# A change to a kernel

A Trainium2 kernel in raw Bass. Each change is traced through the code before it is run; then its result is given, and at the end why.

## The kernel

This version passes the check below. Parts that the changes do not touch are left out, as marked.

~~~python
import concourse.bass as bass
from concourse import mybir
from contextlib import ExitStack
from math import ceil, sqrt
F32 = mybir.dt.float32
BF16 = mybir.dt.bfloat16
F16 = mybir.dt.float16
I32 = mybir.dt.int32
ALU = mybir.AluOpType
ACT = mybir.ActivationFunctionType
AX = mybir.AxisListType.X
P = 128
# ... lines 13 to 17 left out
NB = -(-N // P)
TAIL = N - (NB - 1) * P
W = 260
DW = D + 1
C = 35
WIN = C * P
SLOTS = NB * C
GRAN = 15
NP = 125
# ... lines 27 to 32 stand in the diff
SPB = C // SG
RB = 3
RANKS = -(-NB // RB)
PAIRS = -(-SLOTS // 2)
RK = 4
RP = R // RK
HT = H // P
HG = 30
HN = PER // HG
TC = -(-SLOTS // P)
TOP = N // 2 - 1
FFNS = -(-NB // 2)
LAST = 5 * (NB - 1)
# ... lines 46 to 65 left out
def visits(n):
    b, g = n // SPB, n % SPB
# ... lines 68 to 74 left out
ROOM = max(at + many for n in range(NB * SPB) for c, first, many, at in visits(n))
class Chain:
    def __init__(self, eng, sem):
        self.eng, self.sem, self.n = eng, sem, 0
# ... lines 79 to 82 left out
def program(nc, x, src, dst, etype, w1_0, w2_0, b_0, wf, bf, rel, msg_w, msg_b, upd_w, upd_b,
            gate_w, gate_b, wr, br, w1, b1, w2, b2, out):
    ctx = ExitStack()
    with ctx:
        def sb(name, shape, dt=F32):
            return ctx.enter_context(nc.sbuf_tensor(name, shape, dt))
        def sem(name):
            return ctx.enter_context(nc.semaphore(name))
        t1_d = nc.dram_tensor("t1_d", (NB * P, W), F32).ap()
        t2_d = nc.dram_tensor("t2_d", (NB * P, W), F32).ap()
        types_d = nc.dram_tensor("types_d", (RANKS * RB * C, P), F16).ap()
        relw_d = nc.dram_tensor("relw_d", (R, DW), F32).ap()
        acc_d = nc.dram_tensor("acc_d", (NB * P, W), F32).ap()
        X = sb("X", [P, NB, D])
        accf = sb("accf", [P, NB * W])
        work = sb("work", [P, 11604])
        srci = sb("srci", [P, SLOTS], I32)
        dstf = sb("dstf", [P, SLOTS])
        both = sb("both", [P, 12 * D])
        typ = sb("typ", [P, SLOTS + 1], F16)
        sel = both[:, 0:3 * SG * P].rearrange("p (h j e) -> p h j e", h=3, e=P)
        acc = accf[:, :].rearrange("p (b w) -> p b w", w=W)
        gath = work[:, 0:RG * W].rearrange("p (k w) -> p k w", w=W)
        o = RG * W
        types_w = work[:, o:o + SG * P].bitcast(F16).rearrange("p (h n) -> p h n", h=2)
# ... lines 108 to 115 stand in the diff
        o += 4 * RW
        good = work[:, o:o + RW]
        quarter = work[:, o + RW:o + 2 * RW]
        src_a = work[:, o + 2 * RW:o + 3 * RW].bitcast(I32)
        src_b = work[:, o + 3 * RW:o + 4 * RW].bitcast(I32)
        spot = work[:, o + 4 * RW:o + 5 * RW]
        o += 5 * RW
        spot_q = work[:, o:o + 2 * RW].rearrange("p (r w) -> p r w", r=2)
        o += 2 * RW
        spot_s = work[:, o:o + 2 * RW].rearrange("p (r w) -> p r w", r=2)
# ... lines 126 to 137 stand in the diff
        assert o + (NB * 3 * C + 1) // 2 <= 11604
        o = 0
        feat = accf[:, o:o + 2 * D]
        o += 2 * D
        feat_t = accf[:, o:o + 2 * D]
        o += 2 * D
        xhat = accf[:, o:o + D]
        o += D
        embed = accf[:, o:o + 2 * D].rearrange("p (r d) -> p r d", r=2)
        o += 2 * D
        ffn = accf[:, o:o + D]
        o += D
        ffn_t = accf[:, o:o + D]
        o += D
        row = accf[:, o:o + 2 * W].rearrange("p (r w) -> p r w", r=2)
        o += 2 * W
        typf = accf[:, o:o + SLOTS]
        o += SLOTS
        word = accf[:, o:o + RW].bitcast(I32)
        o += RW
# ... lines 158 to 163 stand in the diff
        u_edge = gath[0:NP, 3, :].bitcast(I32)[:, P:P + 3]
        u_dst = gath[0:NP, 3, :].bitcast(I32)[:, 0:NP]
        u_dstf, u_own = gath[0:NP, 4, 0:NP], gath[0:NP, 4, P:P + 1]
        src_n = work[0:NP, 0:PER].bitcast(I32)
        o = PER
        dst_n = work[0:NP, o:o + PER + 1].bitcast(I32)
        o += PER + 2
        hhi = work[0:NP, o:o + PER // 2].bitcast(BF16)
        o += PER // 2
        hlo = work[0:NP, o:o + PER // 2].bitcast(BF16)
        o += PER // 2
        ohlo = work[0:NP, o:o + HG * P].bitcast(BF16).rearrange("p (r l t) -> p r l t", r=2, l=P)
        o += HG * P
        ohhi = work[0:NP, o:o + HG * NB].bitcast(BF16).rearrange("p (r l t) -> p r l t", r=2, l=NB)
        lo_i = accf[0:NP, 0:PER].bitcast(I32)
        hi_i = accf[0:NP, PER:2 * PER].bitcast(I32)
        o = 2 * PER
        counted = accf[0:NP, o:o + HG * P // 2].bitcast(BF16).rearrange("p (l t) -> p l t", l=P)
        o += HG * P // 2
        wraw = accf[:, o:o + 3 * 2 * D].rearrange("p (m t i) -> p m t i", m=3, t=2)
        o += 3 * 2 * D
        cmp1 = accf[0:NP, o:o + (NB + 1) * GROUPS].rearrange("p (b g) -> p b g", g=GROUPS)
        typi = accf[:, o:o + SLOTS].bitcast(I32)
        descent = dstf[0:NP, 0:PER]
        rel_sb = sel[:, :, :, :].rearrange("p h j e -> p (h j e)")[:, 0:RK * DW].rearrange("p (k w) -> p k w", w=DW)
        dsti = dstf[:, :].bitcast(I32)
        o = RG * W + SG * P + ROOM * P
        f1 = work[:, o:o + 2 * H].rearrange("p (t n) -> p t n", t=2)
        o += 2 * H
        f2 = work[:, o:o + HT * D].rearrange("p (t n) -> p t n", t=HT)
        assert o + HT * D <= 11604
        late = typ[:, :].bitcast(F32)
        sums = late[:, 0:DW]
        turned = late[:, DW + 1:DW + 1 + D]
        hat = late[:, DW + 1 + D:DW + 1 + 2 * D]
        fed_out = accf[:, 0:NB * D].rearrange("p (b d) -> p b d", d=D)
        relb = sb("relb", [P, 3, RK, DW + 1], BF16)
# ... lines 201 to 208 left out
        iof = sb("iof", [P, P])
        iob = sb("iob", [P, P], BF16)
# ... lines 211 to 268 left out
        psE = ctx.enter_context(nc.psum_tensor("psE", [P, 4, 512], F32))
        psT = ctx.enter_context(nc.psum_tensor("psT", [P, 2, 512], F32))
        psY = ctx.enter_context(nc.psum_tensor("psY", [P, 2, 512], F32))
        psR = [psT[:, :, :], psY[:, :, :]]
        psA, psB = psE[:, 2, :], psE[:, 3, :]
# ... lines 274 to 306 left out
        s_sm = sem("s_sm")
# ... lines 308 to 314 left out
        s_feat_t = sem("s_feat_t")
        s_msg = sem("s_msg")
        s_embed = sem("s_embed")
# ... lines 318 to 322 left out
        s_ffn_t = sem("s_ffn_t")
        s_fed = sem("s_fed")
        s_var2 = sem("s_var2")
# ... lines 326 to 337 left out
        s_mm = sem("s_mm")
# ... lines 339 to 367 left out
        s_uzero = sem("s_uzero")
        s_uacc = sem("s_uacc")
        s_uto = sem("s_uto")
        s_uown = sem("s_uown")
        s_utile = sem("s_utile")
        s_usel = sem("s_usel")
        s_uprod = sem("s_uprod")
# ... lines 375 to 389 stand in the diff
            return 2 * q, min(2, SLOTS - 2 * q)
        def due(n, j):
            b = (n - j) // SPB
            return [b] if n >= j and (n - j) % SPB == 0 and b < NB else []
        def due3(n, j):
            return [r for r in range(RANKS) if n == SPB * (RB * r + blocks_of(r)) + j]
        def due2(n, j):
            return [(n - j) // (2 * SPB)] if n >= j and (n - j) % (2 * SPB) == 0 and (n - j) // (2 * SPB) < FFNS else []
        def pair_of(m):
            return range(2 * m, min(2 * m + 2, NB))
        def blocks_of(r):
            return min(RB, NB - RB * r)
        @block.sync
        def _(sp):
# ... lines 404 to 415 left out
            for c in range(NB // U):
                sp.load(firsts, start_i[0:1, U * c:U * c + U])
                for k in range(U):
                    b = U * c + k
                    first = sp.snap(firsts[k], min_val=0, max_val=E - WIN)
                    for a, t, done in ((dst, dsti, s_edst), (src, srci, s_esrc), (etype, typi, s_etyp)):
                        sp.dma_start(t[:, C * b:C * b + C],
                                     a[bass.ds(first, WIN)].rearrange("(p k) -> p k", k=C)).then_inc(done, 16)
            def table():
# ... lines 425 to 429 left out
            def load_old(layer, b):
                if b >= 1:
                    sp.wait_ge(s_mm, summed(layer * SLOTS + C * (b - 1) + MM))
                sp.dma_start(old[:, :], acc_d[P * b:P * b + P, :]).then_inc(s_old, 16)
            def store_row(b):
                sp.wait_ge(s_row, b + 1)
                sp.dma_start(t2_d[P * b:P * b + P, :], row[:, b % 2, :]).then_inc(s_rowd[b % 2], 16)
            def store_types(r):
                w = C * blocks_of(r)
                sp.wait_ge(s_typ_h, r + 1)
                sp.dma_start(types_d[RB * C * r:RB * C * r + w, :], types_h[0:w, r % 2, :]).then_inc(s_typd[r % 2], 16)
# ... lines 441 to 445 left out
            def unordered(layer):
                sp.load(any_drop, unsorted[0:1, layer:layer + 1])
                with sp.If_ne(any_drop, 0):
                    if layer == 1:
                        sp.wait_ge(s_uzero, 1)
                        sp.dma_start(acc_d.rearrange("(b p) w -> p b w", p=P),
                                     old[:, :].unsqueeze(1).broadcast_to([P, NB, W])).then_inc(s_uacc, 16)
                        sp.wait_ge(s_uacc, 16)
                    with sp.Fori(0, UT // SK) as i:
                        for k in range(SK):
                            e0 = (SK * i + k) * NP
                            for n, a in enumerate((src, dst, etype)):
                                sp.dma_start(u_edge[:, n:n + 1], a[bass.ds(e0, NP)].rearrange("(e o) -> e o", o=1),
                                             allow_slow_non_contiguous=True).then_inc(s_uload[k], 16)
                            sp.dma_start(u_dst, dst[bass.ds(e0, NP)].rearrange("(o e) -> o e", o=1).broadcast_to(
                                [NP, NP])).then_inc(s_uload[k], 16)
                            sp.wait_ge(s_uput[k], 16 * (layer * (UT // SK) + i) + 16)
                            sp.sem_inc(s_utile, 1)
            any_drop = sp.alloc_register("any_drop_sp")
            table()
            sp.wait_ge(s_relw, 1)
            sp.dma_start(relw_d.rearrange("(k p) d -> p k d", k=RK), rel_sb[0:RP, :, :]).then_inc(s_relwd, 16)
            sp.wait_ge(s_zerod, 16)
# ... lines 469 to 482 stand in the diff
            unordered(1)
            sp.dma_start(f1, w1.rearrange("(t p) n -> p t n", p=P)).then_inc(s_fw, 16)
            sp.dma_start(f2, w2.rearrange("(t p) n -> p t n", p=P)).then_inc(s_fw, 16)
            load_old(1, 0)
            load_types(0)
            load_types(1)
            for n in range(2, NB * SPB):
                if n % SPB == SPB - 1 and n // SPB + 1 < NB:
                    load_old(1, n // SPB + 1)
# ... lines 492 to 499 left out
        def _(pool):
            pool.memset(ident[:, :], 0.0).then_inc(s_pool, 1)
            pool.memset(ones[:, :], 1.0).then_inc(s_const, 1)
            pool.iota(iof[:, :], [[1, P]], base=0, channel_multiplier=0, allow_small_or_imprecise_dtypes=True).then_inc(s_const, 1)
            pool.iota(iob[:, :], [[1, P]], base=0, channel_multiplier=0, allow_small_or_imprecise_dtypes=True).then_inc(s_const, 1)
# ... lines 505 to 507 left out
            pool.iota(valid[:, :], [[P, NB]], base=0, channel_multiplier=1, allow_small_or_imprecise_dtypes=True).then_inc(s_const, 1)
            pool.iota(shift[:, :], [[-3, DIGITS]], base=3 * (DIGITS - 1), channel_multiplier=0).then_inc(s_const, 1)
            pool.iota(digit[:, :], [[1, TRIALS]], base=1, channel_multiplier=0).then_inc(s_const, 1)
            pool.iota(tid[:, :], [[RP, RK]], base=0, channel_multiplier=1, allow_small_or_imprecise_dtypes=True).then_inc(s_const, 1)
            pool.wait_ge(s_pool, 2)
            pool.affine_select(out=tri[:, :], in_=tri[:, :], compare_op=ALU.is_gt, fill=0.0, base=0,
                               pattern=[[1, P]], channel_multiplier=-1).then_inc(s_const, 1)
            pool.affine_select(out=ident[:, :], in_=ident[:, :], compare_op=ALU.not_equal, fill=1.0, base=0,
# ... lines 516 to 525 stand in the diff
                with pool.If_ne(any_drop, 0):
                    with pool.Fori(0, UT // SK) as i:
                        for k in range(SK):
                            n = layer * (UT // SK) + i
                            pool.wait_ge(s_uload[k], 64 * n + 64)
                            pool.sem_inc(s_turn, 1)
                            if layer == 0:
                                pool.wait_ge(s_td, 16 * (NB // 7))
# ... lines 534 to 536 left out
                            pool.indirect_dma_start(u_rows, None, table, bass.IndirectOffsetOnAxis(
                                ap=u_edge[:, 0:1], axis=0)).then_inc(s_urows[k], 16)
                            if layer == 1:
                                pool.wait_ge(s_relwd, 16)
                                pool.indirect_dma_start(u_rel[:, 0:DW], None, relw_d, bass.IndirectOffsetOnAxis(
                                    ap=u_edge[:, 2:3], axis=0)).then_inc(s_urows[k], 16)
                            pool.wait_ge(s_uto, layer * UT + SK * i + k + 1)
                            pool.sem_inc(s_turn, 1)
                            if layer == 0:
# ... lines 546 to 548 left out
                            pool.indirect_dma_start(u_old, None, acc_d, bass.IndirectOffsetOnAxis(
                                ap=u_edge[:, 1:2], axis=0)).then_inc(s_uold[k], 16)
                            pool.wait_ge(s_uadd, layer * UT + SK * i + k + 1)
                            pool.sem_inc(s_turn, 1)
                            if layer == 0:
# ... lines 554 to 556 left out
                            pool.indirect_dma_start(acc_d, bass.IndirectOffsetOnAxis(ap=u_edge[:, 1:2], axis=0),
                                                    u_old, None).then_inc(s_uput[k], 16)
                    for k in range(SK):
                        pool.wait_ge(s_uput[k], 16 * (layer + 1) * (UT // SK))
# ... lines 561 to 570 left out
        def _(pe):
            pe.wait_ge(s_const, 11)
            pe.wait_ge(s_cnt, 1)
            nc.tensor.matmul(psY[:, 1, 0:NB + 2], ones[0:NP, :], cnt[0:NP, :], start=True, stop=True).then_inc(s_lo, 1)
            for n in range(HN):
                pe.wait_ge(s_oh, n + 1)
                for t in range(HG):
                    ins = nc.tensor.matmul(psY[:, 0, 0:NB], ohlo[:, n % 2, :, t], ohhi[:, n % 2, :, t],
# ... lines 579 to 583 left out
                for m in range(3):
                    for it in range(2):
                        for ot in range(2):
                            ins = nc.tensor.transpose(psE[:, m, it * D + ot * P:it * D + ot * P + P],
# ... lines 588 to 591 left out
            def relations(q):
# ... lines 593 to 595 left out
                for n in range(n0, n0 + many):
# ... lines 597 to 599 left out
                    rows = psR[q % 2][:, n - n0, 0:DW]
                    for c, at in mine:
                        for part in range(3):
                            ins = nc.tensor.matmul(rows, oht[0:RP, g % 2, at, :], relb[0:RP, part, c, 0:DW],
                                                   start=((c, part) == (mine[0][0], 0)),
                                                   stop=((c, part) == (mine[-1][0], 2)))
                ins.then_inc(s_rel, 1)
            def aggregate(layer, n):
                b, k = n // C, n % C
                if k == 0:
                    if b >= 2:
                        pe.wait_ge(s_feat if layer == 0 else s_ev, b - 1)
                    pe.wait_ge(s_old, 16 * (layer * NB + b + 1))
                    nc.tensor.matmul(psE[:, b % 2, 0:DW], ident[:, :], old[:, 0:DW], start=True, stop=False)
# ... lines 614 to 625 stand in the diff
                w = blocks_of(r) * RK * C
                pe.wait_ge(s_rk, r + 1)
                marks = H4[:, :, :, :].rearrange("p b c k -> p (b c k)")[:, 0:w]
                nc.tensor.matmul(psT[:, 0, 0:w], trib[:, :], marks, start=True, stop=True)
                nc.tensor.matmul(psT[:, 1, 0:w], oneb[:, :], marks, start=True, stop=True).then_inc(s_rp, 1)
            def move(b, k):
                n = SPB * b + k // SG
                if k % SG == 0:
                    pe.wait_ge(s_tq, n + 1)
# ... lines 635 to 691 stand in the diff
                                           start=False, stop=(t == 1))
                ins.then_inc(s_fed, 1)
            def turn_types(r):
                w = C * blocks_of(r)
                pe.wait_ge(s_typf, r + 1)
                nc.tensor.transpose(psT[0:w, 0, 0:P], typf[:, RB * C * r:RB * C * r + w], ident[:, :]).then_inc(s_typ_tp, 1)
            def turn_sums(b):
                pe.wait_ge(s_ev, b + 1)
                if b >= 3 and b % 2 == 1:
                    pe.wait_ge(s_hid, 4 * ((b - 3) // 2) + 2)
                elif b >= 4:
                    pe.wait_ge(s_y, b - 3)
                elif b >= 1:
# ... lines 705 to 708 left out
            def mix(b):
# ... lines 710 to 713 left out
                elif b >= 4:
                    pe.wait_ge(s_y, b - 2)
                elif b >= 1:
# ... lines 717 to 757 left out
            def widen(m, part):
# ... lines 759 to 765 left out
                elif part == 2:
# ... lines 767 to 779 left out
            def narrow(b, half):
                m, q = b // 2, b % 2
                bank = (psA, psB)[q]
                if half == 0:
# ... lines 784 to 786 left out
                    elif b == NB - 2:
                        pe.wait_ge(s_score, NB)
                    elif q == 0:
# ... lines 790 to 798 left out
            def after_group(n):
                for m in due(n, 6):
                    turn_sums(m)
                for m in due(n, 12):
                    turn_normed(m)
                for m in due(n, 7):
                    mix(m)
                for m in due(n, 13):
                    scores(m)
                for m in due(n, 8):
                    turn_update(m)
                for m in due(n, 9):
# ... lines 811 to 825 left out
            def second_pass():
# ... lines 827 to 838 left out
                for n in range(told + 1, LAST + 14):
                    after_group(n)
            def total(i):
                pe.wait_ge(s_hits, i + 1)
                nc.tensor.matmul(psE[:, 0, 0:TRIALS], ones[:, :], hits[:, :], start=True, stop=True).then_inc(s_total, 1)
            any_drop = pe.alloc_register("any_drop_pe")
            def unordered(layer):
                pe.load(any_drop, unsorted[0:1, layer:layer + 1])
                with pe.If_ne(any_drop, 0):
                    with pe.Fori(0, UT // SK) as i:
                        for k in range(SK):
                            n = layer * UT + SK * i + k
                            pe.wait_ge(s_usel, n + 1)
                            if layer == 0:
# ... lines 853 to 855 left out
                            nc.tensor.matmul(psE[0:NP, 0, 0:DW], sel[0:NP, 0, 0, 0:NP], u_rows[:, 0:DW],
# ... lines 857 to 860 left out
            pe.wait_ge(s_rp, RANKS)
            pe.wait_ge(s_so, NB)
            pe.wait_ge(s_idx, 1)
            pe.wait_ge(s_var2, NB)
            pe.wait_ge(s_typ_h, RANKS)
# ... lines 866 to 889 left out
            nc.tensor.matmul(psE[:, 1, 0:NB], tri[:, :], tie[:, :], start=True, stop=True)
            nc.tensor.matmul(psT[:, 0, 0:NB], ones[:, :], tie[:, :], start=True, stop=True).then_inc(s_total, 1)
        @block.scalar
        def _(act):
# ... lines 894 to 911 left out
            for b in range(NB):
                if b >= 6:
                    act.wait_ge(s_mean, b - 5)
                nc.scalar.activation(spare[:, b % 6, :], X[:, b, :], ACT.Copy, scale=-1.0 / D,
# ... lines 916 to 927 left out
                    nc.scalar.activation(acc[:, b, 0:D], X[:, b, :], ACT.Identity, scale=rdeg[:, b:b + 1],
                                         bias=less[:, b:b + 1]).then_inc(s_arow, 1)
            act.wait_ge(s_sq, 3)
            nc.scalar.activation(glog[0:RP, :], glog[0:RP, :], ACT.Sigmoid, bias=gb[0:RP, :]).then_inc(s_sqd, 1)
            def places_out(b):
                act.wait_ge(s_sm, SPB * b + SPB)
                nc.scalar.copy(sorted3[:, b, :, :].rearrange("p j k -> p (j k)"), psY[:, b % 2, 0:3 * C]).then_inc(s_so, 1)
# ... lines 935 to 965 stand in the diff
                if b >= 1:
                    act.wait_ge(s_msg, b)
                nc.scalar.copy(feat_t, psE[:, 2, 0:2 * D]).then_inc(s_feat_t, 1)
            def embed_norm(b):
                act.wait_ge(s_embed, b + 1)
                nc.scalar.activation(embed[:, 0, :], embed[:, 1, :], ACT.Square,
                                     accum_out=ssq[:, b:b + 1]).then_inc(s_norm, 1)
# ... lines 973 to 977 left out
            def ffn_turned(b):
# ... lines 979 to 981 left out
                nc.scalar.copy(ffn_t, psE[:, 2, 0:D]).then_inc(s_ffn_t, 1)
            def deviation2(b):
                act.wait_ge(s_var2, b + 1)
# ... lines 985 to 991 left out
            def sums_out(b):
                act.wait_ge(s_mm, summed(SLOTS + C * b + C))
                if b >= 1:
                    act.wait_ge(s_sums_tp, b)
                nc.scalar.copy(sums, psE[:, b % 2, 0:DW]).then_inc(s_ev, 1)
# ... lines 997 to 999 left out
                nc.scalar.activation(mixed, mbs[:, :], ACT.Copy, scale=sums[:, D:DW]).then_inc(s_bias, 1)
# ... lines 1001 to 1026 left out
            def fed_rows(b):
                act.wait_ge(s_f2, b + 1)
                act.wait_ge(s_score, b + 1)
                nc.scalar.activation(fed_out[:, b, :], (psA, psB)[b % 2][:, 0:D], ACT.Copy,
                                     scale=score[:, b:b + 1]).then_inc(s_y, 1)
            def second_pass():
                act.wait_ge(s_rowd[0], 16 * -(-NB // 2))
                act.wait_ge(s_rowd[1], 16 * (NB // 2))
                act.wait_ge(s_typd[0], 16 * -(-RANKS // 2))
                act.wait_ge(s_typd[1], 16 * (RANKS // 2))
                act.wait_ge(s_idx, 1)
                for n in range(SPB, LAST + 26):
# ... lines 1039 to 1043 left out
                    for m in due(n, 10):
                        deviation3(m)
                    for m in due(n, 12):
                        normed_turned(m)
                    for m in due(n, 6):
                        sums_turned(m)
                    for m in due(n, 8):
# ... lines 1051 to 1058 left out
                    for m in due(n, 5):
                        sums_out(m)
            act.wait_ge(s_zero, 1)
            act.dma_start(acc_d.rearrange("(b p) w -> p b w", p=P),
                          zero.unsqueeze(1).broadcast_to([P, NB, W])).then_inc(s_zerod, 16)
# ... lines 1064 to 1068 left out
        def _(dve):
# ... lines 1070 to 1081 left out
            link(v.tensor_scalar(starts[:, 0:NB], iof[:, 0:NB], float(P), None, ALU.mult))
# ... lines 1083 to 1091 left out
            link(v.tensor_scalar(starts[:, :], psY[:, 1, 0:NB + 1], float(GRAN), None, ALU.mult))
# ... lines 1093 to 1095 left out
            link(v.tensor_tensor(bad[:, :], bad[:, :], psY[:, 1, NB + 1:NB + 2], ALU.add))
# ... lines 1097 to 1100 left out
            v.tensor_scalar(b128[:, :], iof[:, 0:NB], float(P), need[:, 0:1], ALU.mult, ALU.add).then_inc(s_win, 1)
# ... lines 1102 to 1106 left out
            for n in range(HN):
                if n >= 2:
                    dve.wait_ge(s_hmm, n - 1)
                for one_hot, bits, wide in ((ohlo, hlo, P), (ohhi, hhi, NB)):
                    ins = v.tensor_tensor(one_hot[:, n % 2, :, :],
                                          bits[:, HG * n:HG * n + HG].unsqueeze(1).broadcast_to([NP, wide, HG]),
                                          counted[:, 0:wide, :], ALU.is_equal)
# ... lines 1114 to 1127 left out
                if n == HN * 3 // 4:
# ... lines 1129 to 1131 left out
                    v.tensor_copy(wt[:, :, :, :].rearrange("p m t i -> p m (t i)"), psE[:, 0:3, :]).then_inc(s_wc, 1)
                    dve.wait_ge(s_etyp, 16 * NB)
                    v.tensor_copy(typ[:, 0:SLOTS], typi)
            dve.wait_ge(s_hist, 1)
            root(degu[:, :], v.tensor_scalar(degu[:, :], psY[:, 0, 0:NB], 1.0, None, ALU.max))
            dve.wait_ge(s_wc, 1)
            v.memset(acc[:, :, D:W], 1.0)
# ... lines 1139 to 1145 left out
            v.tensor_tensor(dstf[:, :].rearrange("p (b k) -> p b k", k=C), dsti.rearrange("p (b k) -> p b k", k=C),
# ... lines 1147 to 1159 left out
            for k in range(4):
                v.tensor_scalar(rel_sb[0:q, k, 0:D], rel_sb[0:q, k, 0:D], glog[0:q, k:k + 1], None, ALU.mult)
                ins = v.tensor_copy(rel_sb[0:q, k, D:DW], glog[0:q, k:k + 1])
            link(ins)
            v.memset(glog[0:1, 0:1], 0.0).then_inc(s_relw, 1)
            dve.wait_ge(s_relwd, 16)
            for part in range(3):
                link(v.tensor_copy(relb[0:q, part, :, 0:DW], rel_sb[0:q, :, :]))
# ... lines 1168 to 1179 stand in the diff
                if n >= 2:
                    dve.wait_ge(s_rel, -(-SG * (n - 1) // 2))
                for c, first, many, at in visits(n):
                    ins = v.tensor_scalar(oht[0:RP, n % 2, at:at + many, :], types[0:RP, n % 2, first:first + many, :],
                                          tid[0:RP, c:c + 1], None, ALU.is_equal)
                ins.then_inc(s_oht, 1)
            def products(q):
                n, many = slots_of(q)
                dve.wait_ge(s_rel, q + 1)
                for i in range(many):
                    dve.wait_ge(s_g[(n + i) % RG], 16 * loads(1, n + i))
                rows = gath[:, n % RG:n % RG + many, 0:DW]
                v.tensor_tensor(rows, rows, psR[q % 2][:, 0:many, 0:DW], ALU.mult).then_inc(s_po, 1)
            def marks(r):
                s0, nb = RB * C * r, blocks_of(r)
                w = C * nb
                d, t, e = dstf[:, s0:s0 + w], typ[:, s0:s0 + w], srci[:, s0:s0 + w]
# ... lines 1197 to 1203 left out
                for c in range(RK):
                    ins = v.tensor_scalar(H4[:, 0:nb, c, :], cc.rearrange("p (b k) -> p b k", k=C), 8.0 + c, None, ALU.is_equal)
# ... lines 1206 to 1212 left out
            def places(r):
# ... lines 1214 to 1222 left out
                link(v.tensor_copy(turn_at[:, RB * r:RB * r + nb, :], before[:, 0:nb, 1:RK, 0]))
                link(v.tensor_tensor(flat[:, 0:m * nb], flat[:, 0:m * nb], psT[:, 0, 0:m * nb], ALU.add))
                link(v.tensor_tensor(before[:, 0:nb, :, :], before[:, 0:nb, :, :], H4[:, 0:nb, :, :], ALU.mult))
                link(v.tensor_reduce(spot[:, 0:w].rearrange("p (b k) -> p b k", k=C),
                                     before[:, 0:nb, :, :].rearrange("p b c k -> p b k c"), AX, ALU.add))
                link(v.tensor_copy(src_a[:, 0:w], spot[:, 0:w]))
                link(v.tensor_scalar(src_b[:, 0:w], src_a[:, 0:w], P - 1, None, ALU.bitwise_and))
                link(v.tensor_scalar(src_a[:, 0:w], src_a[:, 0:w], 7, None, ALU.logical_shift_right))
                v.tensor_copy(spot_q[:, r % 2, 0:w], src_b[:, 0:w])
# ... lines 1232 to 1246 stand in the diff
                pick_edges(0, 0, 0)
# ... lines 1248 to 1278 stand in the diff
                dve.wait_ge(s_mm, summed(C * b + C))
                if b >= 1:
                    dve.wait_ge(s_feat_tp, b)
                v.tensor_copy(inq[:, b:b + 1], psE[:, b % 2, D:DW])
                v.tensor_scalar(has[:, b:b + 1], psE[:, b % 2, D:DW], 0.0, None, ALU.is_gt)
                v.scalar_tensor_tensor(feat[:, 0:D], psE[:, b % 2, 0:D], degu[:, b:b + 1], xhat, ALU.mult, ALU.add)
                v.scalar_tensor_tensor(feat[:, D:2 * D], psE[:, b % 2, 0:D], degu[:, b:b + 1], xhat,
                                       ALU.mult, ALU.mult).then_inc(s_feat, 1)
            def embeddings(b):
                dve.wait_ge(s_msg, b + 1)
                if b >= 1:
                    dve.wait_ge(s_norm, 2 * b)
                link(v.scalar_tensor_tensor(embed[:, 0, :], psE[:, 3, 0:D], has[:, b:b + 1], b0s[:, :], ALU.mult, ALU.add))
                v.scalar_tensor_tensor(embed[:, 1, :], embed[:, 0, :], 0.01, embed[:, 0, :],
                                       ALU.mult, ALU.max).then_inc(s_embed, 1)
# ... lines 1294 to 1297 left out
            def residual(b):
                dve.wait_ge(s_norm, 2 * b + 2)
                link(v.tensor_scalar(ssq[:, b:b + 1], ssq[:, b:b + 1], 1e-12, None, ALU.max))
                link(v.reciprocal(ssq[:, b:b + 1], ssq[:, b:b + 1]))
                link(v.scalar_tensor_tensor(X[:, b, :], embed[:, 1, :], ssq[:, b:b + 1], X[:, b, :], ALU.mult, ALU.add))
                spread(b, 0).then_inc(s_var1, 1)
            def ffn_input(b):
                dve.wait_ge(s_std1, b + 1)
                if b >= 1:
                    dve.wait_ge(s_ffn_tp, b)
                link(v.reciprocal(rstd[:, b:b + 1], rstd[:, b:b + 1]))
                v.tensor_scalar(ffn, X[:, b, :], mv[:, 0:1], rstd[:, b:b + 1], ALU.subtract, ALU.mult).then_inc(s_ffn, 1)
            def fed(b):
                dve.wait_ge(s_fed, b + 1)
                link(v.tensor_tensor(X[:, b, :], X[:, b, :], psE[:, 3, 0:D], ALU.add))
                spread(b, 2).then_inc(s_var2, 1)
            def table_row(b):
# ... lines 1315 to 1318 left out
                v.tensor_copy(row[:, b % 2, D:W], degu[:, b:b + 1].broadcast_to([P, W - D]))
# ... lines 1320 to 1333 left out
            def in_place(r):
                nb, s0 = blocks_of(r), RB * C * r
                w = C * nb
                three = lambda t: t.rearrange("p (b k) -> p b k", k=C)
                moved = sorted3[:, RB * r:RB * r + nb, :, :]
                index, target, bits = srci[:, s0:s0 + w], dstf[:, s0:s0 + w], word[:, 0:w]
                dve.wait_ge(s_so, RB * r + nb)
                dve.wait_ge(s_mm, summed(s0 + w))
# ... lines 1342 to 1347 left out
                if r == RANKS - 1:
                    link(v.tensor_scalar(dstf[:, :], dstf[:, :], gaps[:, 0:1], None, ALU.subtract))
# ... lines 1350 to 1371 left out
            def after_group(n):
                for m in due(n, 14):
                    scored(m)
                for m in due(n, 8):
                    updated(m)
                for m in due(n, 10):
                    renewed(m)
                for m in due(n, 11):
                    last_normed(m)
            def second_pass():
                picked = looked = told = 0
                for q in range(PAIRS):
                    while looked <= min(2 * q + 7, SLOTS - 1) // SG:
                        one_hots(looked)
                        looked += 1
                    while picked <= min(2 * q + 7, SLOTS - 1) // SG:
                        pick_edges(1, picked // SPB, picked % SPB)
# ... lines 1389 to 1393 left out
                for n in range(told + 1, LAST + 15):
                    after_group(n)
            any_drop = dve.alloc_register("any_drop_dve")
            def unordered(layer):
                dve.load(any_drop, unsorted[0:1, layer:layer + 1])
                with dve.If_ne(any_drop, 0):
                    if layer == 1:
                        v.memset(old[:, :], 0.0).then_inc(s_uzero, 1)
                    with dve.Fori(0, UT // SK) as i:
                        for k in range(SK):
                            n = layer * UT + SK * i + k
                            dve.wait_ge(s_uload[k], 64 * (layer * (UT // SK) + i) + 64)
# ... lines 1406 to 1409 left out
                            v.tensor_scalar(sel[0:NP, 0, 0, 0:NP], u_dstf, u_own, None, ALU.is_equal).then_inc(s_usel, 1)
                            if layer == 1:
                                dve.wait_ge(s_urows[k], 16 * (UT // SK) + 32 * i + 32)
                                v.tensor_tensor(u_rows[:, 0:DW], u_rows[:, 0:DW], u_rel[:, 0:DW],
                                                ALU.mult).then_inc(s_uprod, 1)
                            dve.wait_ge(s_uold[k], 16 * (layer * (UT // SK) + i) + 16)
                            dve.wait_ge(s_umm, n + 1)
                            v.tensor_tensor(u_old[:, 0:DW], u_old[:, 0:DW], psE[0:NP, 0, 0:DW], ALU.add).then_inc(s_uadd, 1)
# ... lines 1418 to 1433 left out
            link(v.tensor_scalar(need[:, :], psE[:, 0, 0:1], float(TOP), None, ALU.is_ge))
# ... lines 1435 to 1442 left out
            link(v.tensor_scalar(gain[:, :], psE[:, 0, 0:1], want[:, :], None, ALU.is_ge))
            link(v.tensor_scalar(found[:, :], gain[:, :], 2.0, None, ALU.mult))
            found_i = found[:, :].bitcast(I32)
            for i in range(DIGITS):
# ... lines 1447 to 1451 left out
                link(v.scalar_tensor_tensor(reach[:, :, 0], psE[:, 0, 0:TRIALS], want[:, :],
# ... lines 1453 to 1460 left out
            v.tensor_scalar(need[:, :], psE[:, 0, 0:1], -1.0, float(TOP), ALU.mult, ALU.add)
            v.scalar_tensor_tensor(tie[:, :], score[:, :], thr[:, :], valid[:, :], ALU.is_equal, ALU.mult).then_inc(s_hits, 1)
# ... lines 1463 to 1466 left out
            link(v.tensor_tensor(sm1[:, :], sm1[:, :], psE[:, 1, 0:NB], ALU.add))
# ... lines 1468 to 1490 left out
~~~

## The check

Each version is built for the chip and then run in the instruction-level simulator with its race detector on. The run must end, and the outputs must be finite and agree with the reference within bounds. A version can fail by a data race, a semaphore race, a deadlock, NaN or inf, wrong values, a read of memory that it has not written, or a refusal by the build. The simulator fills memory that was never written with NaN and refuses most reads of bytes that still belong to an earlier tile.

## Change 1, to the kernel above

~~~diff
--- before.py
+++ after.py
@@ -27,6 +27,9 @@
 PER = E // NP
 GROUPS = PER // GRAN
 RG = 18
+RG0 = 24
+SELS = 6
+SENDS = 4
 MM = 6
 MMS = -(-SLOTS // MM)
 SG = 7
@@ -108,8 +111,9 @@
         types = types_w[:, :, :].rearrange("p h (i e) -> p h i e", e=P)
         o += SG * P
         oht = work[:, o:o + ROOM * P].bitcast(BF16).rearrange("p (h v e) -> p h v e", h=2, e=P)
+        gath0 = work[:, 0:RG0 * W].rearrange("p (k w) -> p k w", w=W)
         RW = RB * C
-        o = RG * W
+        o = RG0 * W
         H4 = work[:, o:o + 2 * RW].bitcast(BF16).rearrange("p (b c k) -> p b c k", b=RB, c=RK)
         o += 2 * RW
         before = work[:, o:o + 4 * RW].rearrange("p (b c k) -> p b c k", b=RB, c=RK)
@@ -126,12 +130,6 @@
         o += 2 * RW
         load3 = work[:, o:o + 6 * RW].rearrange("p (r j w) -> p r j w", r=2, j=3)
         o += 6 * RW
-        to_q = work[:, o:o + SG * P].bitcast(F16).rearrange("p (h i q) -> p h i q", h=2, q=P)
-        o += SG * P
-        to_s = work[:, o:o + SG * C].bitcast(BF16).rearrange("p (h i s) -> p h i s", h=2, s=C)
-        o += SG * C
-        to_s3 = work[:, o:o + 3 * SG * C].bitcast(F16).rearrange("p (h i j s) -> p h i j s", h=2, i=SG, j=3)
-        o += 3 * SG * C
         turn_at = work[:, o:o + 3 * NB].rearrange("p (b c) -> p b c", c=3)
         o += 3 * NB
         sorted3 = work[:, o:o + (NB * 3 * C + 1) // 2].bitcast(F16)[:, 0:NB * 3 * C].rearrange("p (b j k) -> p b j k", j=3, k=C)
@@ -158,6 +156,15 @@
         types_h = accf[:, o:o + P].bitcast(F16).rearrange("p (r e) -> p r e", r=2)
         o += P
         early = accf[:, o:o + 3 * NB].rearrange("p (b c) -> p b c", c=3)
+        o += 3 * NB
+        to_q = accf[:, o:o + SENDS * SG * P // 2].bitcast(F16).rearrange("p (h i q) -> p h i q", h=SENDS, q=P)
+        o += SENDS * SG * P // 2
+        to_s = accf[:, o:o + SENDS * SG * C // 2].bitcast(BF16).rearrange("p (h i s) -> p h i s", h=SENDS, s=C)
+        o += SENDS * SG * C // 2
+        to_s3 = accf[:, o:o + SENDS * 3 * SG * C // 2].bitcast(F16).rearrange("p (h i j s) -> p h i j s", h=SENDS, i=SG, j=3)
+        o += SENDS * 3 * SG * C // 2
+        sel_more = accf[:, o:o + (SELS - 3) * SG * P].rearrange("p (h j e) -> p h j e", h=SELS - 3, e=P)
+        assert o + (SELS - 3) * SG * P <= NB * W
         old = both[:, 3 * SG * P:3 * SG * P + W]
         zero = work[:, 11604 - W:11604]
         u_rows, u_rel, u_old = gath[0:NP, 0, :], gath[0:NP, 1, :], gath[0:NP, 2, :]
@@ -375,15 +382,23 @@
         s_umm = sem("s_umm")
         s_uadd = sem("s_uadd")
         s_tb = [sem(f"s_tb{h}") for h in range(2)]
-        s_g = [sem(f"s_g{k}") for k in range(RG)]
+        s_g = [sem(f"s_g{k}") for k in range(RG0)]
         s_uload = [sem(f"s_uload{k}") for k in range(SK)]
         s_urows = [sem(f"s_urows{k}") for k in range(SK)]
         s_uold = [sem(f"s_uold{k}") for k in range(SK)]
         s_uput = [sem(f"s_uput{k}") for k in range(SK)]
         block = ctx.enter_context(nc.Block())
         def loads(layer, n):
+            if layer == 0:
+                return n // RG0 + 1
             r = n % RG
-            return layer * -(-(SLOTS - r) // RG) + n // RG + 1
+            return -(-(SLOTS - r) // RG0) + n // RG + 1
+        def ring(layer, n):
+            return n % (RG if layer else RG0)
+        def picks(layer, n):
+            if layer == 0 and n % SELS >= 3:
+                return sel_more[:, n % SELS - 3, :, :]
+            return sel[:, n % (3 if layer else SELS), :, :]
         def summed(n):
             return n // SLOTS * MMS + -(-(n % SLOTS) // MM)
         def slots_of(q):
@@ -469,14 +484,13 @@
             unordered(0)
             sp.wait_ge(s_td, 16 * (NB // 7))
             load_old(0, 0)
-            for b in range(NB + 2):
+            for b in range(NB + 4):
                 if b + 1 < NB:
                     load_old(0, b + 1)
-                if RB <= b < NB and b % RB == 0:
-                    store_types(b // RB - 1)
-                if b >= 2:
-                    store_row(b - 2)
-            store_types(RANKS - 1)
+                if 4 <= b and b % RB == 1 and (b - 4) // RB < RANKS:
+                    store_types((b - 4) // RB)
+                if b >= 4:
+                    store_row(b - 4)
             sp.wait_ge(s_typd[0], 16 * -(-RANKS // 2))
             sp.wait_ge(s_typd[1], 16 * (RANKS // 2))
             sp.wait_ge(s_idx, 1)
@@ -516,10 +530,11 @@
                                pattern=[[-1, P]], channel_multiplier=1).then_inc(s_const, 1)
             def gathers(layer, table):
                 for n in range(SLOTS):
-                    if n >= RG:
-                        pool.wait_ge(s_mm, summed(layer * SLOTS + n - RG + 1))
-                    pool.indirect_dma_start(gath[:, n % RG, :], None, table, bass.IndirectOffsetOnAxis(
-                        ap=srci[:, n:n + 1], axis=0)).then_inc(s_g[n % RG], 16)
+                    k = ring(layer, n)
+                    if n >= (RG if layer else RG0):
+                        pool.wait_ge(s_mm, summed(layer * SLOTS + n - (RG if layer else RG0) + 1))
+                    pool.indirect_dma_start((gath if layer else gath0)[:, k, :], None, table, bass.IndirectOffsetOnAxis(
+                        ap=srci[:, n:n + 1], axis=0)).then_inc(s_g[k], 16)
             any_drop = pool.alloc_register("any_drop_pool")
             def unordered(layer, table):
                 pool.load(any_drop, unsorted[0:1, layer:layer + 1])
@@ -614,12 +629,11 @@
                 if k % SG == 0:
                     pe.wait_ge(s_sel, (layer * SLOTS + n) // SG + 1)
                 if layer == 0:
-                    pe.wait_ge(s_g[n % RG], 16 * loads(0, n))
+                    pe.wait_ge(s_g[ring(0, n)], 16 * loads(0, n))
                 elif n % 2 == 0:
                     pe.wait_ge(s_po, n // 2 + 1)
-                third = (layer * SLOTS + n) // SG % 3
-                ins = nc.tensor.matmul(psE[:, b % 2, 0:DW], sel[:, third, k % SG, :], gath[:, n % RG, 0:DW],
-                                       start=False, stop=(k == C - 1))
+                ins = nc.tensor.matmul(psE[:, b % 2, 0:DW], picks(layer, n // SG)[:, k % SG, :],
+                                       (gath if layer else gath0)[:, ring(layer, n), 0:DW], start=False, stop=(k == C - 1))
                 if n % MM == MM - 1 or n == SLOTS - 1:
                     ins.then_inc(s_mm, 1)
             def rank(r):
@@ -635,57 +649,71 @@
                     pe.wait_ge(s_t3, n + 1)
                 if k == 0 and b >= 2:
                     pe.wait_ge(s_so, b - 1)
-                ins = nc.tensor.matmul(psY[:, b % 2, 0:3 * C], to_q[:, n % 2, k % SG, :],
-                                       to_s3[:, n % 2, k % SG, :, :].rearrange("p j s -> p (j s)"),
+                ins = nc.tensor.matmul(psY[:, b % 2, 0:3 * C], to_q[:, n % SENDS, k % SG, :],
+                                       to_s3[:, n % SENDS, k % SG, :, :].rearrange("p j s -> p (j s)"),
                                        start=(k == 0), stop=(k == C - 1))
                 if k % SG == SG - 1:
                     ins.then_inc(s_sm, 1)
             def first_pass():
                 rank(0)
-                for n in range(NB * SPB + SPB + 6):
+                for n in range(NB * SPB + 16):
                     b, g = n // SPB, n % SPB
                     if n < NB * SPB:
-                        if b % RB == RB - 1 and b + 1 < NB and g == 2:
-                            rank(b // RB + 1)
+                        for m in due(n + 2, 0):
+                            if m % RB == RB - 1 and m + 1 < NB:
+                                rank(m // RB + 1)
                         for i in range(SG):
                             aggregate(0, SG * n + i)
                     if 0 < n <= NB * SPB:
                         for k in range(SG):
                             move((n - 1) // SPB, SG * ((n - 1) % SPB) + k)
-                    for m in due(n, 10):
+                    for m in due(n, 17):
                         feed_forward(m)
+                    for m in due(n, 15):
+                        turn_ffn(m)
                     for m in due(n, 9):
-                        turn_ffn(m)
-                    for m in due(n, 6):
                         messages(m)
-                    for m in due(n, 5):
+                    for m in due(n, 7):
                         turn_features(m)
-                    for r in due3(n, 4):
+                    for r in due3(n, 3):
                         turn_types(r)
+                for n in range(NB * SPB + 16, LAST + 18):
+                    for m in due(n, 17):
+                        feed_forward(m)
             def turn_features(b):
                 pe.wait_ge(s_feat, b + 1)
-                if b >= 1:
-                    pe.wait_ge(s_ffn_t, b)
+                if b >= 2:
+                    pe.wait_ge(s_ffn_t, b - 1)
+                elif b == 1:
+                    pe.wait_ge(s_feat_t, 1)
                 for t in range(4):
                     ins = nc.tensor.transpose(psE[:, 2, t * P:t * P + P], feat[:, t * P:t * P + P], ident[:, :])
                 ins.then_inc(s_feat_tp, 1)
             def messages(b):
                 pe.wait_ge(s_feat_t, b + 1)
-                if b >= 1:
-                    pe.wait_ge(s_var2, b)
+                if b >= 2:
+                    pe.wait_ge(s_var2, b - 1)
+                elif b == 1:
+                    pe.wait_ge(s_embed, 1)
                 for t in range(4):
                     ins = nc.tensor.matmul(psE[:, 3, 0:D], feat_t[:, t * P:t * P + P], (w1s if t < 2 else w2s)[:, t % 2, :],
                                            start=(t == 0), stop=(t == 3))
                 ins.then_inc(s_msg, 1)
             def turn_ffn(b):
                 pe.wait_ge(s_ffn, b + 1)
-                pe.wait_ge(s_feat_t, b + 1)
+                if b + 1 < NB:
+                    pe.wait_ge(s_feat_t, b + 2)
+                else:
+                    pe.wait_ge(s_ffn_t, b)
                 for t in range(2):
                     ins = nc.tensor.transpose(psE[:, 2, t * P:t * P + P], ffn[:, t * P:t * P + P], ident[:, :])
                 ins.then_inc(s_ffn_tp, 1)
             def feed_forward(b):
                 pe.wait_ge(s_ffn_t, b + 1)
-                pe.wait_ge(s_embed, b + 1)
+                if b + 1 < NB:
+                    pe.wait_ge(s_embed, b + 2)
+                else:
+                    pe.wait_ge(s_var2, b)
                 nc.tensor.matmul(psE[:, 3, 0:D], ident[:, :], bfs[:, :], start=True, stop=False)
                 for t in range(2):
                     ins = nc.tensor.matmul(psE[:, 3, 0:D], ffn_t[:, t * P:t * P + P], wt[:, 0, t, :],
@@ -935,31 +963,31 @@
             def first_pass():
                 act.wait_ge(s_td, 16 * (NB // 7))
                 act.wait_ge(s_zerod, 16)
-                for n in range(NB * SPB + SPB + 7):
+                for n in range(LAST + 23):
                     b, g = n // SPB, n % SPB
-                    for m in due(n, 10):
+                    for m in due(n, 19):
                         ffn_turned(m)
-                    for m in due(n, 6):
+                    for m in due(n, 11):
                         features_turned(m)
-                    for r in due3(n, 5):
+                    for r in due3(n, 7):
                         types_turned(r)
                     if n < NB * SPB:
                         act.wait_ge(s_t1, n + 1)
-                        if n >= 2:
-                            act.wait_ge(s_sm, n - 1)
+                        if n >= SENDS:
+                            act.wait_ge(s_sm, n - SENDS + 1)
                         for i in range(SG):
                             w = b % RB * C + SG * g + i
                             for j in range(3):
-                                ins = nc.scalar.activation(to_s3[:, n % 2, i, j, :], to_s[:, n % 2, i, :], ACT.Copy,
+                                ins = nc.scalar.activation(to_s3[:, n % SENDS, i, j, :], to_s[:, n % SENDS, i, :], ACT.Copy,
                                                            scale=load3[:, b // RB % 2, j, w:w + 1])
                         ins.then_inc(s_t3, 1)
-                    if g == 2 and 0 < b <= NB:
-                        places_out(b - 1)
-                    for m in due(n, 11):
+                    for m in due(n, 9):
+                        places_out(m)
+                    for m in due(n, 22):
                         deviation2(m)
-                    for m in due(n, 8):
+                    for m in due(n, 16):
                         deviation1(m)
-                    for m in due(n, 7):
+                    for m in due(n, 14):
                         embed_norm(m)
             def features_turned(b):
                 act.wait_ge(s_feat_tp, b + 1)
@@ -1168,12 +1196,14 @@
                 if part < 2:
                     link(v.tensor_tensor(rel_sb[0:q, :, :], rel_sb[0:q, :, :], relb[0:q, part, :, 0:DW], ALU.subtract))
             def pick_edges(layer, b, g):
-                n = (layer * NB + b) * SPB + g
-                if n >= 3:
-                    dve.wait_ge(s_mm, summed(SG * (n - 2)))
+                n = b * SPB + g
+                if layer == 1:
+                    dve.wait_ge(s_mm, summed(SLOTS + SG * (n - 2)) if n >= 3 else MMS)
+                elif n >= SELS:
+                    dve.wait_ge(s_mm, summed(SG * (n - SELS + 1)))
                 k = C * b + SG * g
                 for i in range(SG):
-                    ins = v.tensor_scalar(sel[:, n % 3, i, :], iof[:, :], dstf[:, k + i:k + i + 1], None, ALU.is_equal)
+                    ins = v.tensor_scalar(picks(layer, n)[:, i, :], iof[:, :], dstf[:, k + i:k + i + 1], None, ALU.is_equal)
                 ins.then_inc(s_sel, 1)
             def one_hots(n):
                 dve.wait_ge(s_tb[n % 2], 16 * (n // 2 + 1))
@@ -1232,15 +1262,15 @@
                 link(v.tensor_copy(spot_s[:, r % 2, 0:w], src_a[:, 0:w]))
             def sends(n):
                 b, g = n // SPB, n % SPB
-                if n >= 2:
-                    dve.wait_ge(s_sm, n - 1)
+                if n >= SENDS:
+                    dve.wait_ge(s_sm, n - SENDS + 1)
                 w = b % RB * C + SG * g
                 for i in range(SG):
-                    ins = v.tensor_scalar(to_s[:, n % 2, i, :], iob[:, 0:C], spot_s[:, b // RB % 2, w + i:w + i + 1], None,
+                    ins = v.tensor_scalar(to_s[:, n % SENDS, i, :], iob[:, 0:C], spot_s[:, b // RB % 2, w + i:w + i + 1], None,
                                           ALU.is_equal)
                 ins.then_inc(s_t1, 1)
                 for i in range(SG):
-                    ins = v.tensor_scalar(to_q[:, n % 2, i, :], iob[:, :], spot_q[:, b // RB % 2, w + i:w + i + 1], None,
+                    ins = v.tensor_scalar(to_q[:, n % SENDS, i, :], iob[:, :], spot_q[:, b // RB % 2, w + i:w + i + 1], None,
                                           ALU.is_equal)
                 ins.then_inc(s_tq, 1)
             def first_pass():
@@ -1248,31 +1278,31 @@
                 marks(0)
                 places(0)
                 sends(0)
-                for n in range(1, NB * SPB + SPB + 8):
+                for n in range(1, LAST + 24):
                     if n < NB * SPB:
                         pick_edges(0, n // SPB, n % SPB)
                         sends(n)
                         b, g = n // SPB, n % SPB
                         if b % RB == RB - 1 and b + 1 < NB:
-                            if g == 1:
+                            if g == 0:
                                 marks(b // RB + 1)
-                            if g == 4:
+                            if g == 3:
                                 places(b // RB + 1)
                     if n == SPB * (NB - 1) + 1:
                         within()
-                    for m in due(n, 12):
+                    for m in due(n, 23):
                         table_row(m)
-                    for m in due(n, 11):
+                    for m in due(n, 21):
                         fed(m)
+                    for m in due(n, 17):
+                        ffn_input(m)
+                    for m in due(n, 15):
+                        residual(m)
+                    for m in due(n, 13):
+                        embeddings(m)
                     for m in due(n, 9):
-                        ffn_input(m)
-                    for m in due(n, 8):
-                        residual(m)
-                    for m in due(n, 7):
-                        embeddings(m)
-                    for m in due(n, 5):
                         features(m)
-                    for r in due3(n, 3):
+                    for r in due3(n, 5):
                         in_place(r)
             def features(b):
                 link(v.tensor_scalar(xhat, X[:, b, :], mean[:, b:b + 1], rstd[:, b:b + 1], ALU.subtract, ALU.mult))
~~~

### Trace

1. The hunks in order.
- Constants: `RG0 = 24`, `SELS = 6`, `SENDS = 4`.
- `work`: `gath0` has 24 slots and the scratch after it starts at `RG0 * W`. `to_q`, `to_s` and `to_s3` leave `work`.
- `accf`: `to_q`, `to_s`, `to_s3` (four deep) and `sel_more` (three buffers) are added after `early`.
- Semaphores and helpers: `s_g` grows to 24, and `loads`, `ring` and `picks` are new or changed.
- SP: row stores lag by 4 and type stores move.
- Pool: `gathers` uses the ring of each layer.
- PE: `aggregate`, `move`, the `first_pass` offsets, and the waits on banks 2 and 3 of `psE` change.
- ACT: `first_pass` offsets and the `SENDS` depth change.
- DVE: `pick_edges`, `sends` and the `first_pass` offsets change.

2. Space in `work`. 24*260 = 6240 and RW = 105. The scratch takes 2+4+5+2+2+6 = 21 RW = 2205, reaching 8445. N is not printed; `late` needs 770 floats in `typ`, an even SLOTS+1 is needed, and `NB // 7` fits NB = 49. With that NB, `turn_at` ends at 8592 and `sorted3` at 11165, under 11604.

3. Space in `accf`. `early` ends at 4919, `to_q` at 6711, `to_s` at 7201, `to_s3` at 8671 and `sel_more` at 11359. NB*W is 12740, so it fits.

4. Gather ring. Layer 0 leaves ceil((SLOTS-r)/24) increments on slot r. Layer 1 adds `n // RG + 1` on slots 0 to 17, which matches `loads`. Reuse at slot n waits for `summed(n - 23)`, and rounding asks for at most 5 slots more, still below n. Slots 18 to 23 overlap `types_w` and `oht` of the second pass. SP loads types only after `s_idx`. The last `in_place` waits `summed(SLOTS)` = MMS, so PE has finished with those slots.

5. Selection ring. Group n waits `summed(7*(n-5))`, so group n-6 has been consumed. Layer 1 uses n%3 in both writer and reader, and its first three groups wait `MMS`. The semaphore `s_sel` still counts 245 + n. The depth is right.

6. Sends ring. Group n waits `s_sm >= n-3`, so group n-4 has been moved. That move waited for `s_t3`, so ACT has read `to_s` too. This reuse is ordered.

7. Could bank 2 be overwritten? The PE order is features(b) at 5b+7 and ffn(b) at 5b+15, giving f0, f1, n0, f2, n1. `turn_features(b)` waits `s_ffn_t >= b-1`, covering n(b-2). `turn_ffn(b)` waits `s_feat_t >= b+2`, covering f(b+1); the last waits `s_ffn_t >= b`. Every overwrite follows its reader.

8. Bank 3 runs m0@9, m1@14, ff0@17, m2@19. `messages(b)` waits `s_var2 >= b-1` and `feed_forward(b)` waits `s_embed >= b+2`. The same alternation is covered.

9. Deadlock? PE step 5b+7 needs DVE step 5b+9, whose `sends` needs `s_sm` 5b+6, given at PE step 5b+6. PE step 5b+9 needs DVE 5b+11, which needs PE 5b+8. PE step 5b+15 needs DVE 5b+17, which needs PE 5b+14. `rank` at PE 5m-2 needs `marks` at DVE 5m, which needs PE 5m-3. `turn_types` at PE X+3 needs DVE X+5, which needs PE X+2. No cycle appears. SP with NB = 49 stores type rank 16 at b = 52, the last trip of `range(NB + 4)`.

10. `rank(r+1)` now runs at PE step 15r+8 and rewrites bank 0 of `psT`, which ACT reads in `types_turned(r-1)` at ACT step 15r+7. `turn_features(3r)` at PE 15r+7 has waited `s_ffn_t >= 3r-1`, given by ACT at 15r+9. That orders the read first.

11. `fed(b-1)` at 5b+16 now falls between `residual(b)` at 5b+15 and `ffn_input(b)` at 5b+17, which reads `mv[:, 0:1]`. The body of `spread` is left out. Its arguments 0 and 2 may be column offsets, in which case nothing collides; this stays undecided and carries no verdict.

12. Who used the bytes of the relocated buffers just before? `acc` is the same `accf`: ACT fills `acc[:, b, 0:D]` for some of the blocks, and SP's `table()` stores it to `t1_d` on `s_td`. ACT begins its pass with `act.wait_ge(s_td, 16 * (NB // 7))`. DVE's `first_pass` runs `pick_edges(0, 0, 0)`, `marks(0)`, `places(0)`, `sends(0)` with no such wait printed.

13. `sends(0)` skips its wait because n < 4, and writes `to_s` at 6711 and `to_q` at 4919 in `accf`. Groups 1 to 3 skip it as well. `pick_edges` for groups 3 to 5 writes `sel_more` at 8671 onward, also unwaited. These bytes lie in rows of `acc` from about block 18 to 43, which the table DMAs read.

14. Does another chain cover it? DVE waits `s_relwd`, the completion of a DMA that SP issues after `table()`. That proves the table DMAs were issued, not finished: the Trainium skill states that completion on a queue is not FIFO and only the full semaphore count shows a DMA done. `places(0)` depends on PE's `rank(0)`, which needs only `s_rk` in the printed lines.

15. Before the change, the send buffers were in `work`, and the first `accf` writes of DVE in this pass came in `features`, after `s_mm`. That followed the gathers, which need the finished table. Moving the buffers to `accf` loses this protection for the first groups. DVE's call sites are left out, so a wait on `s_td` there cannot be excluded, but the old code had no visible need for one.

16. Weighing. Ring depths, bank waits and loop lags close. The open fault is the write-after-read between `sends(0)` and the `t1_d` stores out of `accf`, met at the start of the first pass. In real time the stores may be over, which would leave the values right, but no printed semaphore orders them. A data race is the forecast, with doubt for the unseen DVE lines.

Verdict before the run: it fails with a data race (chance of passing: 42 in 100).

### Result

The version passed the check. It also gave the right result on a Trainium2 chip.

## Why change 1 passed

A near version deadlocked:

~~~text
DeadlockException: Deadlock detected!
simulate(): machine quiescent with 21 timeline(s) still parked — deadlock:
  core 0 I-17556: parked on SemWait { wait: SyncWait { sync_type: semaphore, id: 139, ant_name: Some("s_old"), wait_mode: sem_ge_imm, wait_value: Some(80), wait_reg: None }, receive_overhead_ns: 29 }
  core 0 I-2108: parked on SemWait { wait: SyncWait { sync_type: semaphore, id: 166, ant_name: Some("s_mm"), wait_mode: sem_ge_imm, wait_value: Some(24), wait_reg: None }, receive_overhead_ns: 8 }
[cut]
~~~

From that version to this one:

~~~diff
--- before.py
+++ after.py
@@ -485,12 +485,11 @@
             sp.wait_ge(s_td, 16 * (NB // 7))
             load_old(0, 0)
-            for b in range(NB + 2):
+            for b in range(NB + 4):
                 if b + 1 < NB:
                     load_old(0, b + 1)
-                if RB <= b < NB and b % RB == 0:
-                    store_types(b // RB - 1)
-                if b >= 2:
-                    store_row(b - 2)
-            store_types(RANKS - 1)
+                if 4 <= b and b % RB == 1 and (b - 4) // RB < RANKS:
+                    store_types((b - 4) // RB)
+                if b >= 4:
+                    store_row(b - 4)
             sp.wait_ge(s_typd[0], 16 * -(-RANKS // 2))
             sp.wait_ge(s_typd[1], 16 * (RANKS // 2))
~~~

The place most likely to break was SP's order of row stores and `old` loads. `table_row` moved to `due(n, 23)`, while `aggregate` at `k == 0` still waits for `s_old`.

In the near version, SP reached `store_row(0)` in trip 2, before `load_old(0, 4)` in trip 3. PE parked at step 20 on `s_old` >= 80, block 4's load, as printed. `move` for group 19 comes later in that step, so `s_sm` stayed at 19. DVE's `sends(23)` waits for `s_sm` >= 20 and precedes `table_row(0)`, so `s_row` never reached 1 and SP never reached the load. The `s_mm` >= 24 line is likely Pool's gather 162, stalled by PE's halt at 23 increments.

The passing lines are `for b in range(NB + 4)` and `if b >= 4: store_row(b - 4)`. At trip b, loads up to b+1 have been issued, so PE can run through step 5b+9. `table_row(b - 4)` runs at DVE step 5b+3, whose `sends` needs only PE step 5b. The new type store at trip 3r+4 also fits: ACT's step 15r+22 needs PE step 15r+19, and the loads allow 15r+29.

The rule comes from the code: SP's in-order waits must not stand before a load that their own producer needs.

The trace in hindsight. The forecast was wrong. Step 9 tested PE against DVE for a cycle, but for SP checked only that the last type store fits in `range(NB + 4)`. It never compared `store_row(b - 4)` with `load_old(0, b + 1)`. Putting `table_row` at 5m+23 beside the `s_old` wait would have shown why the lag had to grow.

Steps 12 to 15 made a missing printed wait into a race. Step 15 said DVE's first `accf` writes in the pass "came in `features`"; parts of `marks` and `places` and the lines leading into the pass are left out, so that was assumed. The race detector reported nothing for `sends(0)` against the table stores; which line orders them is not printed. The passing version has no reported second fault. The space sums and the bank 2 and bank 3 orders in steps 2, 3, 7 and 8 recount correctly.

To carry over. When a pipeline stage is delayed, recheck every in-order queue that waits for its output before issuing a load for a later block: the wait must come after all loads that the delayed stage still needs. A wait missing only from the printed excerpt is not by itself evidence of a race.
